# A change to a kernel

A Trainium2 kernel in raw Bass. Each change is traced through the code before it is run; then its result is given, and at the end why.

## The inputs

From the reference program:

~~~python
kernel_name = 'mk_vit_tower_d1_tok_img256_r4_7624f6'
~~~

The reference program's inputs, by name, type and shape:

~~~text
x: float32 [4, 64, 64, 64]
L0_tok_conv1_w: float32 [16, 64]
L0_tok_conv1_b: float32 [16]
L0_tok_bn_gamma: float32 [16]
L0_tok_bn_beta: float32 [16]
L0_tok_bn_mean: float32 [16]
L0_tok_bn_var: float32 [16]
L0_tok_conv2_w: float32 [9, 16]
L0_tok_conv2_b: float32 [9]
L0_attn_Wq: float32 [64, 64]
L0_attn_bq: float32 [64]
L0_attn_Wk: float32 [64, 64]
L0_attn_bk: float32 [64]
L0_attn_Wv: float32 [64, 64]
L0_attn_bv: float32 [64]
L0_attn_Wo: float32 [64, 64]
L0_attn_bo: float32 [64]
L0_ffn_gate_w: float32 [64, 8]
L0_ffn_gate_b: float32 [8]
L0_ffn_w1: float32 [8, 64, 256]
L0_ffn_b1: float32 [8, 256]
L0_ffn_w2: float32 [8, 256, 64]
L0_ffn_b2: float32 [8, 64]
~~~

## The kernel

This version passes the check below. Parts that the changes do not touch are left out, as marked.

~~~python
from contextlib import ExitStack
import numpy as np
import concourse.bass as bass
from concourse import mybir
F32 = mybir.dt.float32
F32R = mybir.dt.float32r
F16 = mybir.dt.float16
I32 = mybir.dt.int32
ALU = mybir.AluOpType
ACT = mybir.ActivationFunctionType
AX = mybir.AxisListType
P = 128
LN_EPS = 1e-5
BN_EPS = 1e-5
class Order:
    def __init__(self, eng, sem, base):
        self.eng, self.sem, self.base, self.n = eng, sem, base, 0
    def did(self, ins):
        ins.then_inc(self.sem, 1)
        self.n += 1
        return self.n
    def need(self, n):
        self.eng.wait_ge(self.sem, self.base + n)
    def then(self, ins):
        self.need(self.did(ins))
def tower(nc, x, conv1_w, conv1_b, bn_gamma, bn_beta, bn_mean, bn_var, conv2_w, conv2_b,
          Wq, bq, Wk, bk, Wv, bv, Wo, bo, gate_w, gate_b, w1, b1, w2, b2, out, slots_x):
    B, C, HH, WW = x.shape
    CR = conv1_w.shape[0]
    TAPS = conv2_w.shape[0]
    D = WW
    S = C * HH
    N = S // P
    RH = HH // 2
    E = gate_w.shape[1]
    F = w1.shape[2]
    CAP = -(-5 * B * S // (4 * E))
    GQ = 512
    G = S // GQ
    QT = GQ // P
    KC = S // 512
    STEPS = N // 2
    SCALE = float(D) ** -0.5
    LIFT = 8.0 * float(np.log(2.0)) / SCALE
    assert (B, C, HH, WW, CR, TAPS, E, F) == (4, 64, 64, 64, 16, 9, 8, 256)
    HALF = RH * WW
    PCH = HALF // 512
    FC = F // P
    CH = CAP // 512
    assert CH * 512 == CAP
    CENTER_FIRST = [4, 0, 1, 2, 3, 5, 6, 7, 8]
    FR = 20
    NOBODY = float(2 ** 20)
    LAG = 3
    MASK = LAG + 1
    PLAIN = ["", "", "", "aaa", "aaa", "aa", "a", "aaa", "aaa", "aa", "aaa", "aa", "aaa", "aaa", "aa", "aa", ""]
    RING = {
        "plain": PLAIN, "norm": PLAIN, "root": PLAIN, "last": [""] * 17,
        "taps": ["", "tt", "tt", "tt", "taa", "aaa", "ta", "aaa", "taa", "aaa", "aaa", "aaa", "aaa", "aaa", "aaa", "aaa", ""],
        "keys": ["", "", "k", "", "aaak", "aaa", "ak", "aaa", "aa", "k", "aaak", "aaa", "aak", "aaa", "ak", "aaa", "akaaaa"],
        "logits": ["", "", "", "", "aaal", "aaal", "aaal", "aaal", "aaal", "aaal", "aaal", "aaal", "aaa", "aaa", "aa", "", "c"],
    }
    BANK = {
# ... lines 64 to 69 left out
    RP = 4
    R32 = 4
    XR = CH
    BANK["norm"] = BANK["root"] = BANK["plain"]
    with ExitStack() as ctx:
        ctx.enter_context(nc.allow_non_contiguous_dma(reason="small weights, loaded once"))
        def sb(name, shape, dt=F32):
            return ctx.enter_context(nc.sbuf_tensor(name, shape, dt))
        def psum(name, shape):
            return ctx.enter_context(nc.psum_tensor(name, shape, F32))
        def sem(name):
            return ctx.enter_context(nc.semaphore(name))
# ... lines 82 to 85 left out
        ps_m = psum("ps_m", [P, 512])
        ident = sb("ident", [P, P])
        before = sb("before", [P, P])
# ... lines 89 to 95 left out
        wg = sb("wg", [P, D + 2])
# ... lines 97 to 116 left out
        y32 = sb("y32", [P, 512])
        tmp = sb("tmp", [P, 2, 8, WW])
# ... lines 119 to 133 left out
        live_q = sb("live_q", [65, GQ])
        live = sb("live", [65, 2, GQ])
# ... lines 136 to 140 left out
        oT = sb("oT", [P, GQ])
# ... lines 142 to 181 left out
        y_ready = sem("y_ready")
        s_tap = sem("s_tap")
# ... lines 184 to 202 left out
        a_used = sem("a_used")
        max_ready = sem("max_ready")
        mrow_full = sem("mrow_full")
        mrow_ready = sem("mrow_ready")
        s_full = sem("s_full")
        ph_ready = sem("ph_ready")
        pl_ready = sem("pl_ready")
        av_done = sem("av_done")
        oT_ready = sem("oT_ready")
        live_in = sem("live_in")
        post_full = sem("post_full")
        s_dve2 = sem("s_dve2")
        h_ready = sem("h_ready")
        lg_centred = sem("lg_centred")
        lg_exp = sem("lg_exp")
        s_dve3 = sem("s_dve3")
# ... lines 219 to 244 left out
        def wait_apart(eng, semaphore, value):
            eng.wait_ge(semaphore, value)
            eng.sem_inc(waits[eng.engine], 1)
        TAP_ENTRIES = PCH * TAPS
        KEY_ENTRIES = KC + QT * KC
        START = TAP_ENTRIES + KEY_ENTRIES
        count = {kind: len("".join(RING[kind])) for kind in RING}
        ROUND = 4 * count["taps"] + count["norm"] + count["root"] + count["keys"] + count["logits"]
# ... lines 253 to 280 left out
        def entries(kind, j):
            before_j = "".join(RING[kind][:j])
            for i, what in enumerate(RING[kind][j]):
                seen = before_j + RING[kind][j][:i]
                yield len(seen), what, seen.count(what)
        FILLS = E * CAP // (FR * P)
        N_CONST = 10 + 4 * 8 + 2 + 5
        ND1 = TAPS
# ... lines 289 to 291 left out
        ROUNDS = B + 1
# ... lines 293 to 320 left out
            def load_x(b):
                for half in range(2):
                    lo = 0 if half == 0 else RH - 1
                    sp.dma_start(
                        xh[half:P:2, 1 - half:RH + 2 - half, :],
                        x[bass.ds(b, 1), :, lo:lo + RH + 1, :].rearrange("a c r w -> (a c) r w")).then_inc(x_in, 16)
                    sp.dma_start(
                        xc[C * half:C * (half + 1), :],
                        x[bass.ds(b, 1), :, RH * half:RH * (half + 1), :].rearrange("a c r w -> (a c) (r w)"),
                    ).then_inc(x_in, 16)
            def store_h(b):
                wait_apart(sp, h_ready, G * (b + 1))
                sp.dma_start(out[bass.ds(b, 1)].rearrange("a (p n) d -> p (a n) d", p=P),
                             h[:, bass.ds(b % 2 * N, N), :]).then_inc(stored, 16)
                wait_apart(sp, stored, (b + 1) * 16)
                sp.sem_inc(h_free, 1)
# ... lines 337 to 366 left out
        def _(pool):
# ... lines 368 to 390 left out
            def put(at, rows):
                pool.indirect_dma_start(slots_x, bass.IndirectOffsetOnAxis(ap=at, axis=0),
                                        rows, None, bounds_check=E * CAP - 1,
                                        oob_is_err=False).then_inc(put_done, 16)
            PUT_AT = (1, 2, 4, 6, 8, 10, 12, 13)
# ... lines 396 to 412 left out
            def finish(base):
                wait_apart(pool, put_ready, B + 1)
                for n in range(N):
                    put(put_at[:, n:n + 1], xw[:, n, :])
# ... lines 417 to 432 left out
        def _(pe):
# ... lines 434 to 440 left out
            def q_product(t, g):
                for part in range(2):
                    mm = pe.matmul(ps_m[:], wq_p[:, part, :], xT[:, bass.ds(g * GQ, GQ)], start=(part == 0),
                                   stop=(part == 1))
                mm.then_inc(q_full, 1)
            def ring_free(base, p):
                if p >= 2:
                    pe.wait_ge(a_used, base + p - 1)
            def a_product(base, p, par, a):
                ring_free(base, p)
                qt, kc = a % QT, a // QT
                pe.matmul(ps_a[:, p % 2, :], q1[:, par, qt * P:(qt + 1) * P], kh[:, kc * 512:(kc + 1) * 512],
                          start=True, stop=True).then_inc(a_full, 1)
            def tap_product(base, p, par, k):
                ring_free(base, p)
                for part in range(2):
                    mm = pe.matmul(ps_a[:, p % 2, :], tapw[:, part, CENTER_FIRST[k], :, :], y[:, par, :],
                                   start=(part == 0), stop=(part == 1))
                mm.then_inc(a_full, 1)
            def k_product(base, p, im, c):
                ring_free(base, p)
                pe.wait_ge(xt_ready, KC * im + c + 1)
                for part in range(2):
                    mm = pe.matmul(ps_a[:, p % 2, :], wk_p[:, part, :], xT[:, c * 512:(c + 1) * 512],
                                   start=(part == 0), stop=(part == 1))
                mm.then_inc(a_full, 1)
            def logits_product(base, p, im, c):
                ring_free(base, p)
                pe.wait_ge(x2_ready, KC * im + c + 1)
                for n in range(4):
                    mm = pe.matmul(ps_a[:, p % 2, n * 2 * E:(n + 1) * 2 * E], y[:, c % 2, n * P:(n + 1) * P], gw_p[:],
                                   start=True, stop=True)
                mm.then_inc(a_full, 1)
            def count_product(base, p, im):
                ring_free(base, p)
                pe.wait_ge(cp_ready, im + 1)
                pe.matmul(ps_a[:, p % 2, 0:E], before[:], cum[:, 1, N - 1, :], start=True, stop=False)
                pe.matmul(ps_a[:, p % 2, 0:E], ones[:], carry[:], start=False, stop=True).then_inc(a_full, 1)
            def conv_product(im, i):
                pe.wait_ge(x_in, 64 * (im + 1))
                pe.matmul(ps_m[:], w1bd[:], xc[:, bass.ds(i * 512, 512)], start=True, stop=True).then_inc(conv1, 1)
            def transposed(c, full):
                for n in range(4):
                    mm = pe.transpose(ps_m[:, n * P:(n + 1) * P],
                                      xhl[:, 4 * c + n, :, :].rearrange("p t d -> p (t d)"), ident[:])
                mm.then_inc(full, 1)
            def max_rows(t):
                pe.wait_ge(max_ready, t + 1)
                pe.matmul(ps_m[D:D + QT, 0:P], rowmax[:], ident[:], start=True, stop=True).then_inc(mrow_full, 1)
            def start():
                pe.wait_ge(s_dset, 10)
                conv_product(0, 0)
                for i in range(PCH):
                    pe.wait_ge(y_ready, i + 1)
                    if i + 1 < PCH:
                        conv_product(0, i + 1)
                    for k in range(TAPS):
                        tap_product(0, i * TAPS + k, i % 2, k)
                pe.wait_ge(xn_ready, 1)
                transposed(0, xt_full)
                pe.wait_ge(xt_ready, 1)
                q_product(0, 0)
                pe.wait_ge(q_ready, 1)
                for c in range(KC):
                    if c >= 1:
                        pe.wait_ge(xt_ready, c + 1)
                    if c + 1 < KC:
                        transposed(c + 1, xt_full)
                    p = TAP_ENTRIES + c * (QT + 1)
                    k_product(0, p, 0, c)
                    pe.wait_ge(kh_ready, c + 1)
                    for i in range(QT):
                        a_product(0, p + 1 + i, 0, c * QT + i)
                max_rows(0)
            def weigh(t0, j, part, im=None):
                src, ready = ((ph, ph_ready), (pl, pl_ready))[part]
                if im is not None and j % 4 == 0 and part == 0:
                    pe.wait_ge(xs_ready, 4 * im + j // 4 + 1)
                pe.wait_ge(ready, t0 + j + 1)
                for i in range(2):
                    mm = pe.matmul(ps_o[:], xs[:, 2 * j + i, :], src[:, j % RP, i * 512:(i + 1) * 512],
                                   start=(j == 0 and i == 0 and part == 0), stop=(j == STEPS - 1 and i == 1 and part == 1))
                if part:
                    mm.then_inc(av_done, 1)
            def project(t):
                pe.wait_ge(live_in, t + 1)
                for qt in range(QT):
                    mm = pe.matmul(ps_m[:, qt * (D + 2):(qt + 1) * (D + 2)], oT[:, qt * P:(qt + 1) * P], wg[:],
                                   start=True, stop=True)
                mm.then_inc(post_full, 1)
            def bank(im, g, kind, j, before_it):
                what = BANK[kind][j]
                t = im * G + g
                if what == "conv":
                    pe.wait_ge(mrow_ready, t + 1)
                    conv_product(im + 1, g - 1)
                    return
                if before_it is None:
                    wait_apart(pe, mrow_ready, t + 1)
                elif before_it == "conv":
                    pe.wait_ge(y_ready, PCH * (im + 1) + g)
                elif before_it == "q":
                    wait_apart(pe, q_ready, t + 2)
                elif before_it == "post":
                    wait_apart(pe, h_ready, t)
                elif kind == "keys":
                    wait_apart(pe, xt_ready, KC * (im + 1) + int(before_it[1]) + 1)
                else:
                    wait_apart(pe, x2_ready, KC * (im - 1) + int(before_it[1]) + 1)
                if what == "q":
                    if kind == "keys":
                        pe.wait_ge(xt_ready, KC * (im + 1) + 1)
                    q_product(t + 1, 0 if kind == "keys" else g + 1)
                elif what == "post":
                    project(t - 1)
                elif kind == "keys":
                    if what == "T0":
                        wait_apart(pe, xn_ready, im + 2)
                    transposed(int(what[1]), xt_full)
                else:
                    if what in ("T0", "T6"):
                        wait_apart(pe, x2_split, 2 * (im - 1) + 1 + (what == "T6"))
                    transposed(int(what[1]), x2_full)
            def ring(im, g, par, kind, base, p, what, n):
                nxt = im + 1 if kind == "keys" else im
                if what == "a":
                    if n == 0:
                        pe.wait_ge(q_ready, im * G + g + 2)
                    if kind == "keys" and n % QT == 0:
                        pe.wait_ge(kh_ready, KC * nxt + n // QT + 1)
                    a_product(base, p, 1 - par, n)
                elif what == "t":
                    if n == 0:
                        pe.wait_ge(y_ready, PCH * (im + 1) + g)
                    tap_product(base, p, 1 - par, n)
                elif what == "k":
                    k_product(base, p, nxt, n)
                elif what == "l":
                    logits_product(base, p, im - 1, n)
                else:
                    count_product(base, p, im - 1)
            def group(im, g, par, kind, base, more):
                t0 = (im * G + g) * STEPS
                first = isinstance(g, int) and g == 0
                last_bank = None
                if -1 in BANK[kind]:
                    bank(im, g, kind, -1, None)
                    last_bank = BANK[kind][-1]
                for j in range(STEPS):
                    if j >= LAG:
                        lagged = (t0, j - LAG)
                    else:
                        lagged = None if first else (t0 - STEPS, STEPS - LAG + j)
                    pe.wait_ge(ph_ready, t0 + j - 1) if j >= 2 or not (first and kind == "plain") else None
                    if j == 0:
                        pe.wait_ge(mrow_ready, im * G + g + 1)
                    here = list(entries(kind, j))
                    for i in range(4):
                        if i < 2:
# ... lines 600 to 603 left out
                            if i == 1:
                                mm.then_inc(s_full, 1)
                        elif lagged is not None:
                            if j == LAG and i == 2 and not first:
                                pe.wait_ge(oT_ready, im * G + g)
                            weigh(*lagged, i - 2, im if first else None)
                        if i == 1 and j in BANK[kind] and not (BANK[kind][j] == "post" and kind == "plain" and first):
                            bank(im, g, kind, j, last_bank)
                            last_bank = BANK[kind][j]
                        if i < len(here):
                            p, what, n = here[i]
                            ring(im, g, par, kind, base, p, what, n)
                if kind == "keys":
                    for i, (p, what, n) in enumerate(entries(kind, STEPS)):
# ... lines 618 to 623 left out
                    for p, what, n in entries(kind, STEPS):
                        ring(im, g, par, kind, base, p, what, n)
            def finish(base):
                t0 = (B * G - 1) * STEPS
                for i in range(2 * LAG):
                    weigh(t0, STEPS - LAG + i // 2, i % 2)
                project(B * G - 1)
                for c in range(KC):
                    if c == 0:
                        pe.wait_ge(h_ready, B * G)
                        pe.wait_ge(x2_split, 2 * B - 1)
                    else:
                        pe.wait_ge(x2_ready, KC * (B - 1) + c)
                    if c == 6:
                        pe.wait_ge(x2_split, 2 * B)
                    transposed(c, x2_full)
                    if c >= 1:
                        logits_product(base, c - 1, B - 1, c - 1)
                logits_product(base, KC - 1, B - 1, KC - 1)
                count_product(base, KC, B - 1)
            stream(pe, start, group, finish)
            with pe.Fori(0, E // 2) as pair:
                def turn_in(c):
                    k = pair * (2 * CH) + c
                    wait_apart(pe, xmhl_ready, k + 1)
                    for i in range(4):
                        mm = pe.transpose(ps_a[:, c % 2, i * P:(i + 1) * P],
                                          xmhl[:, i, :, :].rearrange("p t d -> p (t d)"), ident[:])
                    mm.then_inc(xmT_full, 1)
                def hidden(c):
                    k = pair * (2 * CH) + c
                    if c % CH == 0:
                        pe.wait_ge(w_ready, pair * 2 + c // CH + 1)
                    pe.wait_ge(xmT_ready, k + 1)
                    for f in range(FC):
                        for part in range(2):
                            mm = pe.matmul(ps_s[:, 2 * (c % 2) + f, :], w1p[:, c // CH, part, f * P:(f + 1) * P],
                                           xmT[:, c % 2, :], start=(part == 0), stop=(part == 1))
                        mm.then_inc(hid_full, 1)
                def result(c):
                    k = pair * (2 * CH) + c
                    pe.wait_ge(hid_a, k + 1)
                    pe.wait_ge(hid_b, k + 1)
                    for f in range(FC):
                        mm = pe.matmul(ps_o[0:D, :], w2s[:, c // CH, f, :], hid[:, c % 2, f, :],
                                       start=(f == 0), stop=(f == 1))
                    mm.then_inc(yT_full, 1)
                def turn_out(c):
                    k = pair * (2 * CH) + c
                    wait_apart(pe, yT_ready, k + 1)
                    wait_apart(pe, ym_read, k + XR)
                    for i in range(4):
                        mm = pe.transpose(ps_m[:, i * D:(i + 1) * D], yT[c % 2][:, i * P:(i + 1) * P], ident[0:D, 0:D])
                    mm.then_inc(ym_full, 1)
                turn_in(0)
                for c in range(2 * CH):
# ... lines 680 to 687 left out
        def _(act):
# ... lines 689 to 694 left out
            def relu(im, i, par):
                act.wait_ge(conv1, PCH * im + i + 1)
                act.activation(y[:, par, :], ps_m[:], ACT.Relu,
                               bias=bn_bias[:], scale=bn_scale[:]).then_inc(y_high, 1)
            def root(nth, a, b):
                act.wait_ge(var_ready, nth + 1)
                act.activation(sd[:, a:b], var[:, a:b], ACT.Sqrt).then_inc(sd_ready, 1)
            def take_xT(im, c):
                act.wait_ge(xt_full, im * KC + c + 1)
                act.activation(xT[:, c * 512:(c + 1) * 512], ps_m[:], ACT.Copy).then_inc(xt_ready, 1)
            def take_x2(im, c, base, places):
                if c >= 2:
                    wait_apart(act, a_full, base + places[c - 2] + 1)
                act.wait_ge(x2_full, im * KC + c + 1)
                act.activation(y[:, c % 2, :], ps_m[:], ACT.Copy).then_inc(x2_ready, 1)
            def take_k(im, base, p, c):
                act.wait_ge(a_full, base + p + 1)
                act.activation(kh[:, c * 512:(c + 1) * 512], ps_a[:, p % 2, :], ACT.Identity,
                               bias=bk2[:]).then_inc(kh_ready, 1)
            def take_q(t, par):
                act.wait_ge(q_full, t + 1)
                act.activation(q2[0:D, par, :], ps_m[0:D, :], ACT.Identity, bias=bq2[0:D, :])
                act.activation(q1[:, par, :], ps_m[:], ACT.Identity, bias=bq2[:]).then_inc(qh_ready, 1)
            def take_o(t):
                act.wait_ge(av_done, (t + 1) * STEPS)
                act.activation(oT[:], ps_o[:], ACT.Copy).then_inc(oT_ready, 1)
            def exp_logits(im):
                act.wait_ge(lg_centred, im + 1)
                act.activation(lg_e, lg[:], ACT.Exp).then_inc(lg_exp, 1)
            def start():
                act.wait_ge(s_dset, 9)
                for i in range(PCH):
                    relu(0, i, i % 2)
                root(0, 0, N)
                take_xT(0, 0)
                take_q(0, 0)
                for c in range(KC):
                    if c + 1 < KC:
                        take_xT(0, c + 1)
                    take_k(0, 0, TAP_ENTRIES + c * (QT + 1), c)
            def bank(im, g, par, kind, j, base):
                what = BANK[kind][j]
                if what == "conv":
                    relu(im + 1, g - 1, 1 - par)
                elif what == "q":
                    take_q(im * G + g + 1, 1 - par)
                elif what != "post" and kind == "keys":
                    take_xT(im + 1, int(what[1]))
                elif what != "post":
                    take_x2(im - 1, int(what[1]), base,
                            [p for jj in range(STEPS) for p, w, _ in entries(kind, jj) if w == "l"])
# ... lines 746 to 777 left out
            def finish(base):
                take_o(B * G - 1)
                root(2 * B, N + 24, 2 * N)
                for c in range(KC):
                    take_x2(B - 1, c, base, list(range(KC)))
                exp_logits(B - 1)
            stream(act, start, group, finish)
            with act.Fori(0, E // 2) as pair:
                def take_xm(c):
                    act.wait_ge(xmT_full, pair * (2 * CH) + c + 1)
                    act.activation(xmT[:, c % 2, :], ps_a[:, c % 2, :], ACT.Copy).then_inc(xmT_ready, 1)
# ... lines 789 to 802 left out
        def _(dve):
# ... lines 804 to 850 left out
            dve.scalar_tensor_tensor(out=bn_bias[:], in0=bn_t[:, 3:4], scalar=bn_scale[:], in1=bn_raw[:, 2:3],
                                     op0=ALU.mult, op1=ALU.add).then_inc(s_dset, 1)
            dve.wait_ge(s_pset, 2)
            dve.tensor_copy(wg[:, 0:D], ps_m[:, 256:256 + D]).then_inc(s_dset, 1)
            dve.sem_inc(h_free, 1)
            def spread(v, n0, n1):
                return v.unsqueeze(2).to_broadcast([P, n1 - n0, D])
            def ln_place(which, n0, n1):
                return (xcen[:, n0:n1, :], xw[:, n0:n1, 0:D])[which]
            def ln_mean(order, im, which, n0, n1):
                src = h[:, bass.ds(im % 2 * N + n0, n1 - n0), :]
                order.then(dve.tensor_reduce(ln_s[:, which, 0, n0:n1], src, AX.X, ALU.add))
                order.then(dve.tensor_scalar(ln_s[:, which, 1, n0:n1], ln_s[:, which, 0, n0:n1], 1.0 / D, None, ALU.mult))
            def ln_centre(order, im, which, n0, n1):
                src = h[:, bass.ds(im % 2 * N + n0, n1 - n0), :]
                order.then(dve.tensor_tensor(ln_place(which, n0, n1), src, spread(ln_s[:, which, 1, n0:n1], n0, n1), ALU.subtract))
            def ln_squares(order, which, n0, n1):
                v = ln_place(which, n0, n1)
                if which == 0:
                    scratch = xhl[:, n0:n1, 0, :]
                else:
                    scratch = tmp[:].rearrange("p a r w -> p (a r) w")[:, 0:n1 - n0, :]
                order.then(dve.tensor_tensor(scratch, v, v, ALU.mult))
                order.then(dve.tensor_reduce(ln_q[:, which, n0:n1], scratch, AX.X, ALU.add))
                order.then(dve.tensor_scalar(var[:, which * N + n0:which * N + n1], ln_q[:, which, n0:n1], 1.0 / D, LN_EPS,
                                             ALU.mult, ALU.add))
            def ln_scale(order, which, n0, n1):
                v = ln_place(which, n0, n1)
                order.then(dve.reciprocal(ln_s[:, which, 2, n0:n1], sd[:, which * N + n0:which * N + n1]))
                order.then(dve.tensor_tensor(v, v, spread(ln_s[:, which, 2, n0:n1], n0, n1), ALU.mult))
            def ln_high(order, which, n0, n1):
                order.then(dve.tensor_copy(xhl[:, n0:n1, 0, :].bitcast(F32R), ln_place(which, n0, n1)))
            def ln_low(which, n0, n1, ready):
                dve.tensor_tensor(xhl[:, n0:n1, 1, :].bitcast(F32R), ln_place(which, n0, n1), xhl[:, n0:n1, 0, :],
                                  ALU.subtract).then_inc(ready, 1)
            ND_LN1, ND_LN2 = 9, 24
            def ln1(im, at):
                return Order(dve, s_ln1, im * ND_LN1 + at)
            def ln2(im, at):
                return Order(dve, s_ln2, im * ND_LN2 + at)
            def cast_xs(im, i):
                quarter = slice(8 * i, 8 * i + 8)
                order = Order(dve, s_cast, im * 4 + i)
                order.then(dve.tensor_copy(xs[:, quarter, 0:63], xcen[:, quarter, 0:63]))
                dve.tensor_tensor(xs[:, quarter, 65:128], xcen[:, quarter, 0:63], xs[:, quarter, 0:63],
                                  ALU.subtract).then_inc(xs_ready, 1)
            def low_y(im, i, par):
                dve.wait_ge(y_high, PCH * im + i + 1)
                order = Order(dve, s_tap, (im * PCH + i) * ND1)
                order.then(dve.tensor_scalar(y32[D:P, :], ps_m[D:P, :], bn_scale[D:P, :], bn_bias[D:P, :],
                                             ALU.mult, ALU.add))
                dve.scalar_tensor_tensor(out=y[D:P, par, :], in0=y32[D:P, :], scalar=0.0,
                                         in1=y[D:P, par, :].bitcast(F32),
                                         op0=ALU.max, op1=ALU.subtract).then_inc(y_ready, 1)
            def tap(im, i, base, p, kk):
                order = Order(dve, s_tap, (im * PCH + i) * ND1 + 1 + max(kk - 1, 0))
                mine = h[:, bass.ds(im % 2 * N + i * 8, 8), :]
                k = CENTER_FIRST[kk]
                dr, dc = k // 3, k % 3 - 1
                w0, w1_ = max(0, -dc), min(WW, WW - dc)
                wd = ps_a[:, p % 2, :].rearrange("p (r w) -> p r w", w=WW)[:, :, w0:w1_]
                src = xh[:, bass.ds(i * 8 + dr, 8), w0 + dc:w1_ + dc]
                if kk == 0:
                    dve.wait_ge(x_in, 64 * (im + 1))
                dve.wait_ge(a_full, base + p + 1)
                if kk == 0:
                    dve.tensor_tensor(mine, wd, src, ALU.mult).then_inc(a_used, 1)
                else:
                    dve.tensor_tensor(tmp[:, kk % 2, :, w0:w1_], wd, src, ALU.mult).then_inc(a_used, 1)
                    dve.wait_ge(a_used, base + p + 1)
                    order.then(dve.tensor_tensor(mine[:, :, w0:w1_], mine[:, :, w0:w1_],
                                                 tmp[:, kk % 2, :, w0:w1_], ALU.add))
                if kk == TAPS - 1:
                    dve.sem_inc(x_free, 1)
            def low_k(im, base, p, c):
                dve.wait_ge(kh_ready, KC * im + c + 1)
                dve.scalar_tensor_tensor(out=kl[0:D, c * 512:(c + 1) * 512], in0=ps_a[0:D, p % 2, :],
                                         scalar=bk2[0:D, :], in1=kh[0:D, c * 512:(c + 1) * 512].bitcast(F32),
                                         op0=ALU.add, op1=ALU.subtract).then_inc(a_used, 1)
            def reduce_a(base, p, a):
                dve.wait_ge(a_full, base + p + 1)
                dve.tensor_reduce(mx[:, a % QT, a // QT:a // QT + 1], ps_a[:, p % 2, :], AX.X, ALU.max).then_inc(a_used, 1)
            def whole_max(t, used):
                dve.wait_ge(a_used, used)
                dve.tensor_reduce(rowmax[:], mx[:], AX.X, ALU.max).then_inc(max_ready, 1)
            def take_max(t, par):
                dve.wait_ge(mrow_full, t + 1)
                dve.scalar_tensor_tensor(
                    out=q2[D:D + QT, par, :].rearrange("p (q c) -> p q c", q=QT),
                    in0=ps_m[D:D + QT, 0:P].unsqueeze(1).to_broadcast([QT, QT, P]), scalar=LIFT,
                    in1=own[D:D + QT, :, :], op0=ALU.subtract, op1=ALU.mult).then_inc(mrow_ready, 1)
            def low_q(t, par):
                dve.wait_ge(qh_ready, t + 1)
                dve.scalar_tensor_tensor(out=q1[D:P, par, :], in0=ps_m[D:P, :], scalar=bq2[D:P, :],
                                         in1=q1[D:P, par, :].bitcast(F32), op0=ALU.add, op1=ALU.subtract)
                dve.tensor_scalar(live_q[D:D + 1, :], ps_m[D:D + 1, :], bq2[D:D + 1, :], 0.0,
                                  ALU.add, ALU.not_equal).then_inc(q_ready, 1)
            def new_live(t, g, par):
                dve.wait_ge(q_ready, t + 1)
                dve.scalar_tensor_tensor(out=live[D:D + 1, par, :], in0=kh[D:D + 1, bass.ds(g * GQ, GQ)].bitcast(F32), scalar=0.0,
                                         in1=live_q[D:D + 1, :], op0=ALU.not_equal, op1=ALU.mult)
            def mask_row(t, par):
                dve.wait_ge(oT_ready, t + 1)
                dve.tensor_copy(oT[D:D + 1, :], live[D:D + 1, par, :]).then_inc(live_in, 1)
                dve.wait_ge(live_in, t + 1)
            def residual(im, g):
                order = Order(dve, s_dve2, (im * G + g) * ND2)
                mine = h[:, bass.ds(im % 2 * N + g * QT, QT), :]
                dve.wait_ge(post_full, im * G + g + 1)
                got_o = ps_m[:, 0:QT * (D + 2)].rearrange("p (q d) -> p q d", d=D + 2)
                order.then(dve.reciprocal(post[:, 0, :], got_o[:, :, D:D + 1].rearrange("p q a -> p (q a)")))
                order.then(dve.tensor_tensor(post[:, 1, :], post[:, 0, :],
                                             got_o[:, :, D + 1:D + 2].rearrange("p q a -> p (q a)"), ALU.mult))
                order.then(dve.tensor_tensor(att[:], got_o[:, :, 0:D],
                                             post[:, 1, :].unsqueeze(2).to_broadcast([P, QT, D]), ALU.mult))
                order.then(dve.tensor_tensor(att[:], att[:], bo_all[:].unsqueeze(1).to_broadcast([P, QT, D]), ALU.add))
                dve.tensor_tensor(mine, mine, att[:], ALU.add).then_inc(h_ready, 1)
                assert order.n == ND2
                wait_apart(dve, h_ready, im * G + g + 1)
            def over_e(v):
                return v.unsqueeze(2).to_broadcast([P, N, E])
            def over_n(v):
                return v.unsqueeze(1).to_broadcast([P, N, E])
            def take_logits(base, p, c):
                wait_apart(dve, a_full, base + p + 1)
                dve.tensor_reduce(lg[:, 4 * c:4 * c + 4, :], ps_a[:, p % 2, 0:8 * E].rearrange("p (n t e) -> p n e t", e=E, t=2),
                                  AX.X, ALU.add).then_inc(a_used, 1)
            def choose(im, used):
                order = Order(dve, s_dve3, im * ND3)
                wait_apart(dve, a_used, used)
                order.then(dve.tensor_tensor(lg[:], lg[:], over_n(gb_all[:]), ALU.add))
                order.then(dve.tensor_reduce(rt[:, 0, :], lg[:], AX.X, ALU.max))
                order.then(dve.tensor_tensor(oneh[:], lg[:], over_e(rt[:, 0, :]), ALU.is_equal))
                order.then(dve.tensor_tensor(oneh[:], oneh[:], over_n(e_down[:]), ALU.mult))
                order.then(dve.tensor_reduce(rt[:, 1, :], oneh[:], AX.X, ALU.max))
                dve.tensor_tensor(lg[:], lg[:], over_e(rt[:, 0, :]), ALU.subtract).then_inc(lg_centred, 1)
                order.then(dve.tensor_tensor(oneh[:], oneh[:], over_e(rt[:, 1, :]), ALU.is_equal))
                order.then(dve.tensor_copy(cum[:, 0, :, :], oneh[:]))
                src = 0
                for s in (1, 2, 4, 8, 16):
                    order.did(dve.tensor_copy(cum[:, 1 - src, 0:s, :], cum[:, src, 0:s, :]))
                    ins = dve.tensor_tensor(cum[:, 1 - src, s:N, :], cum[:, src, s:N, :], cum[:, src, 0:N - s, :], ALU.add)
                    src = 1 - src
                    if s < 16:
                        order.then(ins)
                    else:
                        ins.then_inc(cp_ready, 1)
                assert order.n == 16, order.n
            def places(im, base, p):
                order = Order(dve, s_dve3, im * ND3 + 16)
                wts = xw[:, :, D:D + 1].rearrange("p n a -> p (n a)")
                numbers = xw[:, :, D + 1:D + 2].rearrange("p n a -> p (n a)")
                wait_apart(dve, lg_exp, im + 1)
                order.then(dve.tensor_reduce(rt[:, 2, :], lg_e, AX.X, ALU.add))
                order.did(dve.reciprocal(rt[:, 3, :], rt[:, 2, :]))
                dve.wait_ge(a_full, base + p + 1)
                order.did(dve.tensor_tensor(carry[:], carry[:], cum[:, 1, N - 1, :], ALU.add))
                dve.tensor_copy(cbase[:], ps_a[:, p % 2, 0:E]).then_inc(a_used, 1)
                dve.wait_ge(a_used, base + p + 1)
                order.then(dve.tensor_tensor(cum[:, 0, :, :], cum[:, 1, :, :], over_n(cbase[:]), ALU.add))
                order.then(dve.tensor_tensor(cum[:, 0, :, :], cum[:, 0, :, :], oneh[:], ALU.mult))
                order.did(dve.tensor_reduce(rt[:, 4, :], cum[:, 0, :, :], AX.X, ALU.add))
                order.then(dve.tensor_tensor(oneh[:], oneh[:], over_n(e_base[:]), ALU.mult))
                order.then(dve.tensor_reduce(rt[:, 5, :], oneh[:], AX.X, ALU.add))
                order.then(dve.tensor_scalar(rt[:, 0, :], rt[:, 4, :], float(CAP), None, ALU.is_le))
                order.did(dve.tensor_tensor(wts, rt[:, 3, :], rt[:, 0, :], ALU.mult))
                order.did(dve.tensor_scalar(rt[:, 1, :], rt[:, 0, :], -4.0 * E * CAP, 4.0 * E * CAP, ALU.mult, ALU.add))
                order.did(dve.tensor_copy(numbers, token[:]))
                order.then(dve.tensor_scalar(rt[:, 2, :], rt[:, 4, :], -1.0, None, ALU.add))
                order.then(dve.tensor_tensor(rt[:, 2, :], rt[:, 2, :], rt[:, 5, :], ALU.add))
                order.did(dve.tensor_scalar(token[:], token[:], float(S), None, ALU.add))
                dve.tensor_tensor(put_at[:], rt[:, 2, :], rt[:, 1, :], ALU.add).then_inc(put_ready, 1)
                assert order.n == ND3 - 16, order.n
            def start():
                for i in range(PCH):
                    low_y(0, i, i % 2)
                    for kk in range(TAPS):
                        tap(0, i, 0, i * TAPS + kk, kk)
                dve.wait_ge(zero_out, 16 * FILLS)
                o = ln1(0, 0)
                ln_mean(o, 0, 0, 0, N)
                ln_centre(o, 0, 0, 0, N)
                ln_squares(o, 0, 0, N)
                dve.sem_inc(var_ready, 1)
                dve.wait_ge(sd_ready, 1)
                ln_scale(o, 0, 0, N)
                ln_high(o, 0, 0, N)
                ln_low(0, 0, N, xn_ready)
                assert o.n == ND_LN1, o.n
                low_q(0, 0)
                for c in range(KC):
                    p = TAP_ENTRIES + c * (QT + 1)
                    low_k(0, 0, p, c)
                    if c == 0:
                        new_live(0, 0, 0)
                    for i in range(QT):
                        reduce_a(0, p + 1 + i, c * QT + i)
                whole_max(0, START)
                take_max(0, 0)
                for i in range(4):
                    cast_xs(0, i)
# ... lines 1052 to 1101 left out
            def rest_var(im):
                ln_mean(ln2(im, 15), im, 1, 24, N)
                ln_centre(ln2(im, 17), im, 1, 24, N)
                ln_squares(ln2(im, 18), 1, 24, N)
                dve.sem_inc(var_ready, 1)
            def rest_scale(im):
                dve.wait_ge(sd_ready, 2 * im + 3)
                o = ln2(im, 21)
                ln_scale(o, 1, 24, N)
                ln_high(o, 1, 24, N)
                ln_low(1, 24, N, x2_split)
                assert 21 + o.n == ND_LN2, o.n
            def group(im, g, par, kind, base, more):
# ... lines 1115 to 1118 left out
                post_at = [j for j in BANK[kind] if BANK[kind][j] == "post"][0]
                if kind == "logits":
                    residual(im - 1, G - 1)
                if kind == "taps":
                    dve.wait_ge(h_free, im + 1)
                    low_y(im + 1, g - 1, 1 - par)
                def ring(p, what, n):
                    if what == "a":
                        reduce_a(base, p, n)
                    elif what == "t":
                        tap(im + 1, g - 1, base, p, n)
                    elif what == "k":
                        low_k(im + 1, base, p, n)
                    elif what == "l":
                        take_logits(base, p, n)
                for j in range(STEPS):
                    between(im, g, par, kind, more, j)
                    if j == q_at:
                        low_q(t + 1, 1 - par)
                        if first:
                            new_live(t + 1, g + 1, 1 - par)
                    if j == MASK and not first:
                        mask_row(t - 1, 1 - par)
                        if kind != "last":
                            new_live(t + 1, 0 if kind == "keys" else g + 1, 1 - par)
                    if j == post_at and not first:
                        residual(im, g - 1)
                    for p, what, n in entries(kind, j):
                        ring(p, what, n)
                if kind == "keys":
                    for p, what, n in entries(kind, STEPS):
                        ring(p, what, n)
                    mask_row(t, par)
                if kind == "last":
                    return
                whole_max(t + 1, base + count[kind] - (kind == "logits"))
                take_max(t + 1, 1 - par)
                if kind == "keys":
                    dve.wait_ge(av_done, (t + 1) * STEPS)
                    cast_xs(im + 1, 3)
                if kind == "logits":
                    choose(im - 1, base + count[kind] - 1)
                    places(im - 1, base, count[kind] - 1)
            def finish(base):
                mask_row(B * G - 1, 1)
                residual(B - 1, G - 1)
                rest_var(B - 1)
                rest_scale(B - 1)
                for c in range(KC):
                    take_logits(base, c, c)
                choose(B - 1, base + KC)
                places(B - 1, base, KC)
            stream(dve, start, group, finish)
            with dve.Fori(0, E // 2) as pair:
                order = Order(dve, s_dve4, pair * ND4)
                def parts(c):
                    k = pair * (2 * CH) + c
                    wait_apart(dve, xm_in[c % XR], (pair * 2 + c // XR + 1) * 16)
                    if c >= 1:
                        wait_apart(dve, xmT_full, k)
                    order.then(dve.tensor_copy(xmhl[:, :, 0, :].bitcast(F32R), xm[:, c % XR, :, 0:D]))
                    dve.tensor_tensor(xmhl[:, :, 1, :].bitcast(F32R), xm[:, c % XR, :, 0:D], xmhl[:, :, 0, :],
                                      ALU.subtract).then_inc(xmhl_ready, 1)
                def to_add(c):
# ... lines 1183 to 1187 left out
                    dve.tensor_tensor(rows, ps_m[:, 0:4 * D].rearrange("p (a d) -> p a d", d=D),
                                      xm[:, c % XR, :, D:D + 1].to_broadcast([P, 4, D]), ALU.mult).then_inc(ym_read, 1)
                    dve.wait_ge(ym_read, k + 1 + XR)
                    order.then(dve.tensor_scalar(yscr, rows, 0.0, None, ALU.min))
# ... lines 1192 to 1197 left out
                for c in range(2 * CH):
# ... lines 1199 to 1207 left out
                    dve.tensor_scalar(hid[:, c % 2, 1, :], ps_s[:, 2 * (c % 2) + 1, :],
                                      b1c[:, bass.ds(e, 1), 1:2].rearrange("p a b -> p (a b)"), 0.0,
                                      ALU.add, ALU.max).then_inc(hid_b, 1)
                    if c + 1 < 2 * CH:
                        parts(c + 1)
# ... lines 1213 to 1216 left out
_INS = ['x', 'L0_tok_conv1_w', 'L0_tok_conv1_b', 'L0_tok_bn_gamma', 'L0_tok_bn_beta', 'L0_tok_bn_mean',
# ... lines 1218 to 1220 left out
def kernel(**inputs):
# ... lines 1222 to 1225 left out
    for name in _INS:
        a = np.ascontiguousarray(inputs[name])
        arrays[f"in_{name}"] = a
        args.append(nc.dram_tensor(f"in_{name}", a.shape, mybir.dt.from_np(a.dtype), kind="ExternalInput").ap())
    b, c, hh, ww = inputs['x'].shape
    slots = -(-5 * b * c * hh // 4)
    args.append(nc.dram_tensor("out_0", (b, c * hh, ww), F32, kind="ExternalOutput").ap())
    args.append(nc.dram_tensor("slots_x", (slots, ww + 2), F32).ap())
# ... lines 1234 to 1237 left out
~~~

## The check

Each version is built for the chip and then run in the instruction-level simulator with its race detector on. The run must end, and the outputs must be finite and agree with the reference within bounds. A version can fail by a data race, a semaphore race, a deadlock, NaN or inf, wrong values, a read of memory that it has not written, or a refusal by the build. The simulator fills memory that was never written with NaN and refuses most reads of bytes that still belong to an earlier tile.

## Change 1, to the kernel above

~~~diff
--- before.py
+++ after.py
@@ -52,7 +52,6 @@
     FR = 20
     NOBODY = float(2 ** 20)
     LAG = 3
-    MASK = LAG + 1
     PLAIN = ["", "", "", "aaa", "aaa", "aa", "a", "aaa", "aaa", "aa", "aaa", "aa", "aaa", "aaa", "aa", "aa", ""]
     RING = {
         "plain": PLAIN, "norm": PLAIN, "root": PLAIN, "last": [""] * 17,
@@ -209,7 +208,7 @@
         pl_ready = sem("pl_ready")
         av_done = sem("av_done")
         oT_ready = sem("oT_ready")
-        live_in = sem("live_in")
+        live_ready = sem("live_ready")
         post_full = sem("post_full")
         s_dve2 = sem("s_dve2")
         h_ready = sem("h_ready")
@@ -522,13 +521,13 @@
                                    start=(j == 0 and i == 0 and part == 0), stop=(j == STEPS - 1 and i == 1 and part == 1))
                 if part:
                     mm.then_inc(av_done, 1)
-            def project(t):
-                pe.wait_ge(live_in, t + 1)
+            def project(t, par):
                 for qt in range(QT):
-                    mm = pe.matmul(ps_m[:, qt * (D + 2):(qt + 1) * (D + 2)], oT[:, qt * P:(qt + 1) * P], wg[:],
-                                   start=True, stop=True)
+                    dst = ps_m[:, qt * (D + 2):(qt + 1) * (D + 2)]
+                    pe.matmul(dst, oT[:, qt * P:(qt + 1) * P], wg[:], start=True, stop=False)
+                    mm = pe.matmul(dst, live[D:D + 1, par, qt * P:(qt + 1) * P], wg[D:D + 1, :], start=False, stop=True)
                 mm.then_inc(post_full, 1)
-            def bank(im, g, kind, j, before_it):
+            def bank(im, g, par, kind, j, before_it):
                 what = BANK[kind][j]
                 t = im * G + g
                 if what == "conv":
@@ -552,7 +551,9 @@
                         pe.wait_ge(xt_ready, KC * (im + 1) + 1)
                     q_product(t + 1, 0 if kind == "keys" else g + 1)
                 elif what == "post":
-                    project(t - 1)
+                    wait_apart(pe, live_ready, t)
+                    wait_apart(pe, oT_ready, t)
+                    project(t - 1, 1 - par)
                 elif kind == "keys":
                     if what == "T0":
                         wait_apart(pe, xn_ready, im + 2)
@@ -584,7 +585,7 @@
                 first = isinstance(g, int) and g == 0
                 last_bank = None
                 if -1 in BANK[kind]:
-                    bank(im, g, kind, -1, None)
+                    bank(im, g, par, kind, -1, None)
                     last_bank = BANK[kind][-1]
                 for j in range(STEPS):
                     if j >= LAG:
@@ -608,7 +609,7 @@
                                 pe.wait_ge(oT_ready, im * G + g)
                             weigh(*lagged, i - 2, im if first else None)
                         if i == 1 and j in BANK[kind] and not (BANK[kind][j] == "post" and kind == "plain" and first):
-                            bank(im, g, kind, j, last_bank)
+                            bank(im, g, par, kind, j, last_bank)
                             last_bank = BANK[kind][j]
                         if i < len(here):
                             p, what, n = here[i]
@@ -627,7 +628,10 @@
                 t0 = (B * G - 1) * STEPS
                 for i in range(2 * LAG):
                     weigh(t0, STEPS - LAG + i // 2, i % 2)
-                project(B * G - 1)
+                pe.wait_ge(h_ready, B * G - 1)
+                pe.wait_ge(live_ready, B * G)
+                pe.wait_ge(oT_ready, B * G)
+                project(B * G - 1, 1)
                 for c in range(KC):
                     if c == 0:
                         pe.wait_ge(h_ready, B * G)
@@ -902,12 +906,15 @@
                 dve.scalar_tensor_tensor(out=y[D:P, par, :], in0=y32[D:P, :], scalar=0.0,
                                          in1=y[D:P, par, :].bitcast(F32),
                                          op0=ALU.max, op1=ALU.subtract).then_inc(y_ready, 1)
-            def tap(im, i, base, p, kk):
-                order = Order(dve, s_tap, (im * PCH + i) * ND1 + 1 + max(kk - 1, 0))
+            products = (tmp[:, 0, :, :], tmp[:, 1, :, :], y32[:].rearrange("p (r w) -> p r w", w=WW))
+            def tap_columns(kk):
+                dc = CENTER_FIRST[kk] % 3 - 1
+                return max(0, -dc), min(WW, WW - dc)
+            def tap(im, i, base, p, kk, entry_before=None):
                 mine = h[:, bass.ds(im % 2 * N + i * 8, 8), :]
                 k = CENTER_FIRST[kk]
                 dr, dc = k // 3, k % 3 - 1
-                w0, w1_ = max(0, -dc), min(WW, WW - dc)
+                w0, w1_ = tap_columns(kk)
                 wd = ps_a[:, p % 2, :].rearrange("p (r w) -> p r w", w=WW)[:, :, w0:w1_]
                 src = xh[:, bass.ds(i * 8 + dr, 8), w0 + dc:w1_ + dc]
                 if kk == 0:
@@ -916,12 +923,27 @@
                 if kk == 0:
                     dve.tensor_tensor(mine, wd, src, ALU.mult).then_inc(a_used, 1)
                 else:
-                    dve.tensor_tensor(tmp[:, kk % 2, :, w0:w1_], wd, src, ALU.mult).then_inc(a_used, 1)
-                    dve.wait_ge(a_used, base + p + 1)
-                    order.then(dve.tensor_tensor(mine[:, :, w0:w1_], mine[:, :, w0:w1_],
-                                                 tmp[:, kk % 2, :, w0:w1_], ALU.add))
+                    if kk == 2:
+                        dve.wait_ge(y_ready, PCH * im + i + 1)
+                    if kk >= 4:
+                        Order(dve, s_tap, (im * PCH + i) * ND1 + 1).need(kk - 3)
+                    dve.tensor_tensor(products[kk % 3][:, :, w0:w1_], wd, src, ALU.mult).then_inc(a_used, 1)
+                if kk >= 2:
+                    add_tap(im, i, kk - 1, entry_before)
                 if kk == TAPS - 1:
+                    add_tap(im, i, kk, base + p + 1)
+                    order = Order(dve, s_tap, (im * PCH + i) * ND1)
+                    order.need(ND1)
                     dve.sem_inc(x_free, 1)
+                return base + p + 1
+            def add_tap(im, i, kk, used):
+                w0, w1_ = tap_columns(kk)
+                mine = h[:, bass.ds(im % 2 * N + i * 8, 8), w0:w1_]
+                order = Order(dve, s_tap, (im * PCH + i) * ND1 + 1 + kk - 1)
+                dve.wait_ge(a_used, used)
+                if kk >= 2:
+                    order.need(0)
+                order.did(dve.tensor_tensor(mine, mine, products[kk % 3][:, :, w0:w1_], ALU.add))
             def low_k(im, base, p, c):
                 dve.wait_ge(kh_ready, KC * im + c + 1)
                 dve.scalar_tensor_tensor(out=kl[0:D, c * 512:(c + 1) * 512], in0=ps_a[0:D, p % 2, :],
@@ -948,11 +970,7 @@
             def new_live(t, g, par):
                 dve.wait_ge(q_ready, t + 1)
                 dve.scalar_tensor_tensor(out=live[D:D + 1, par, :], in0=kh[D:D + 1, bass.ds(g * GQ, GQ)].bitcast(F32), scalar=0.0,
-                                         in1=live_q[D:D + 1, :], op0=ALU.not_equal, op1=ALU.mult)
-            def mask_row(t, par):
-                dve.wait_ge(oT_ready, t + 1)
-                dve.tensor_copy(oT[D:D + 1, :], live[D:D + 1, par, :]).then_inc(live_in, 1)
-                dve.wait_ge(live_in, t + 1)
+                                         in1=live_q[D:D + 1, :], op0=ALU.not_equal, op1=ALU.mult).then_inc(live_ready, 1)
             def residual(im, g):
                 order = Order(dve, s_dve2, (im * G + g) * ND2)
                 mine = h[:, bass.ds(im % 2 * N + g * QT, QT), :]
@@ -1024,8 +1042,9 @@
             def start():
                 for i in range(PCH):
                     low_y(0, i, i % 2)
+                    entry = None
                     for kk in range(TAPS):
-                        tap(0, i, 0, i * TAPS + kk, kk)
+                        entry = tap(0, i, 0, i * TAPS + kk, kk, entry)
                 dve.wait_ge(zero_out, 16 * FILLS)
                 o = ln1(0, 0)
                 ln_mean(o, 0, 0, 0, N)
@@ -1122,11 +1141,12 @@
                 if kind == "taps":
                     dve.wait_ge(h_free, im + 1)
                     low_y(im + 1, g - 1, 1 - par)
+                tap_entry = [None]
                 def ring(p, what, n):
                     if what == "a":
                         reduce_a(base, p, n)
                     elif what == "t":
-                        tap(im + 1, g - 1, base, p, n)
+                        tap_entry[0] = tap(im + 1, g - 1, base, p, n, tap_entry[0])
                     elif what == "k":
                         low_k(im + 1, base, p, n)
                     elif what == "l":
@@ -1137,18 +1157,15 @@
                         low_q(t + 1, 1 - par)
                         if first:
                             new_live(t + 1, g + 1, 1 - par)
-                    if j == MASK and not first:
-                        mask_row(t - 1, 1 - par)
+                    if j == post_at and not first:
+                        residual(im, g - 1)
                         if kind != "last":
                             new_live(t + 1, 0 if kind == "keys" else g + 1, 1 - par)
-                    if j == post_at and not first:
-                        residual(im, g - 1)
                     for p, what, n in entries(kind, j):
                         ring(p, what, n)
                 if kind == "keys":
                     for p, what, n in entries(kind, STEPS):
                         ring(p, what, n)
-                    mask_row(t, par)
                 if kind == "last":
                     return
                 whole_max(t + 1, base + count[kind] - (kind == "logits"))
@@ -1160,7 +1177,6 @@
                     choose(im - 1, base + count[kind] - 1)
                     places(im - 1, base, count[kind] - 1)
             def finish(base):
-                mask_row(B * G - 1, 1)
                 residual(B - 1, G - 1)
                 rest_var(B - 1)
                 rest_scale(B - 1)
~~~

### Trace

1. Diff, in order.
 - `MASK` goes.
 - Semaphore `live_in` becomes `live_ready`.
 - `project(t, par)` drops its wait and adds a K=1 matmul per `qt` from `live` and `wg[D:D+1, :]` into `ps_m`.
 - `bank` takes `par`; its post branch waits on `live_ready` and `oT_ready`.
 - PE `finish` gains waits on `h_ready`, `live_ready`, `oT_ready`.
 - `tap` rotates three product buffers (`tmp[:, 0]`, `tmp[:, 1]`, `y32`) and delays each add by one tap, counted on `s_tap`.
 - `new_live` increments `live_ready`.
 - `mask_row` and its calls go.
 - `new_live` moves from j = 4 to `post_at`, after `residual`.

2. Shapes: S = 4096, G = 8, PCH = 4, KC = 8, STEPS = 16, ND1 = 9. The parity of t equals that of g.

3. New matmul legality. `live[D:D+1, par, qt*P:...]` is [1,128] at partition 64, and `wg[D:D+1, :]` is [1,66] at partition 64, both F32. Output is 128 partitions by 66 columns; four groups take 264 of 512 columns of one bank. Start partition 64 is an allowed row position.
 The first matmul of each `qt` starts the group and the second adds with `start=False`. The next `qt` clears bits of the whole bank, but the earlier group is already closed and its data remains. The Trainium skill's PSUM page says only bits are cleared, so all four results stand.

4. Do the two matmuls collide as different row tiles? The first uses all 128 rows and the second uses the strip at row 64, inside the first. They are not disjoint row tiles running side by side, and the TensorE page says matmuls start and complete in program order. The remaining doubt is small.

5. What does `oT` row 64 hold now? `take_o` copies all of `ps_o`, so row 64 is the sum over `xs[:, :, 64]`. Previously it was replaced by the live row. `cast_xs` writes columns 0:63 and 65:128 only; columns 63 and 64 are set in left-out lines. If column 64 is zero, the K=1 matmul gives exactly the old live contribution. The reserved gap between high and low parts fits a zero column, but the deciding line is not printed, so this stays a residual risk of wrong values.

6. `live_ready` counts. `new_live(0)` in `start` gives 1. Group t issues `new_live(t+1)`, giving t+2. `project(t-1)` waits for `live_ready >= t`, which means `new_live(t-1)` is done. At t = 1 it waits for 1; at t = 10 for 10; `finish` waits for 32, reached in group 30 since "last" (t = 31) issues none. Slot: `1 - par` in group t is (t-1)%2, and `finish` uses 1 for t = 31. These match.

7. Overwrite of `live` while PE reads it. `new_live(t+1)` writes slot `1 - par`, read by `project(t-1)`. In non-first groups it follows `residual(im, g-1)`, which waits `post_full >= t`; that is incremented by the last matmul of `project(t-1)`. In the logits group, `residual(im-1, G-1)` runs at the top, before `q_at`. In group 0 of image 0, slot 1 has no earlier reader. The `post_full` wait closes it.

8. Is `new_live` at `post_at` too early for `kh` in the keys group? It needs chunk 0 of the next image, produced at j = 2 with `low_k` waiting `kh_ready`. In the passing code DVE did `mask_row` at j = 4 and PE's post waited on it, so a `post_at` below 4 would have stopped DVE in `residual`. Thus `post_at >= 4`, after j = 2. Likewise the old `new_live` at 4 waited `q_ready` t+2, from `low_q` at `q_at`, so `q_at <= 4 <= post_at`. No self-wait arises.

9. Reads of `kh` before it is overwritten: DVE's last old-image read is `new_live` in the group before keys. Later `reduce_a` increments of `a_used`, then `whole_max` and `mrow_ready`, follow it on DVE; PE's k product and ACT's `take_k` depend on those.

10. Waits removed with `mask_row`: `oT_ready >= t+1` and `live_in`. Post now waits `oT_ready >= t` on PE, covering the read of `oT`. Overwriting `oT` by `take_o(t)` needs `av_done` from weighs issued after `project(t-1)` on PE, so it is ordered.

11. `ps_o` at an image change. `weigh` at j = LAG waits `oT_ready` only when not first. For the logits group the old order came through `mask_row(t, par)` before `take_max`. Now PE has the post branch's `wait_apart(pe, oT_ready, t)`. Is it before i = 2 of j = 3? The ring has "l" at j = 4 with T0 before it, and T0 needs h from `residual`, which needs post. With T0, its ACT copy and post all preceding j = 4, and banks issued at i == 1, post falls no later than j = 3, i = 1. The new wait therefore precedes the first `start=True` into `ps_o`. `BANK` itself is left out.

12. `ps_m` in `finish`: `h_ready >= 31` says `residual` of t = 30 has read the bank. `oT_ready >= 32` needs `take_o(31)`, fed by the six weighs before it. No cycle: DVE waits only on `post_full` there.

13. Tap counters, base X = 9(im*4+i). `low_y` makes X+1. `add_tap(1)` has no need(0), but waits `a_used` past tap 1, which also covers tap 0's write of `mine`. `add_tap(2)` waits X+2, true after add 1. `add_tap(8)` waits X+8, after add 7. The end needs X+9: 1 + 8 adds. Exact.

14. Product reuse. kk = 4 uses slot 1 and waits X+2, the completion of add 1. kk = 5 uses slot 2 and waits X+3, add 2. kk = 8 waits X+6, add 5. kk = 1, 2, 3 reuse slots last read in the previous chunk, closed by need(9). `y32` at kk = 2 is also `low_y` scratch; `y_ready >= 4*im+i+1` closes that read. The next `low_y` follows need(9).

15. RAW of a product: `entry_before` is base+p+1 of the previous tap, so entries of other kinds between them only raise `a_used` further. `tap_entry` starts as None, and kk = 0 and 1 do not use it.

16. A product now stays in `tmp` across `between`. `ln_squares` with `which == 1` also uses `tmp`. `between` is left out; the printed image-end work (`rest_var`) is not inside the tap run. ln2 work in a tap group could overwrite a pending product; nothing printed shows it.

17. Weighing: all counts, slots and replaced waits close, as far as the printed lines show. The riskiest new access is PE's read of `live`, closed by `post_full` in `residual` before `new_live`. Residual doubts are `xs` column 64 and `between` using `tmp`, either giving wrong values. The forecast is a pass.

Verdict before the run: it passes the check (chance of passing: 77 in 100).

### Result

The version passed the check.

## Why change 1 passed

A near version failed with a data race:

~~~text
PsumBankConflict: PSUM bank conflict (core 0): PE WRITE(ps_m) and the earlier DVE READ(ps_m) both use PSUM bank 7, partitions 0-31, and nothing orders them: the earlier instruction is DVE instruction #2002 and engine PE is only synchronized with DVE instructions through #1999.
Prior Instruction I-11173 : DVE TensorTensor wait:S[s_dve2]>=122 out=[dt.float32@att_set:[[256, 128], [1, 256]]] in=[dt.float32@ps_m_set:[[512, 128], [66, 4], [1, 64]], dt.float32@post_set+4:[[8, 128], [1, 4], [0, 64]]] op=AluOpType.mult  update:S[s_dve2]++1
[cut]
~~~

From that version to this one:

~~~diff
--- before.py
+++ after.py
@@ -629,4 +629,5 @@
                 for i in range(2 * LAG):
                     weigh(t0, STEPS - LAG + i // 2, i % 2)
+                pe.wait_ge(h_ready, B * G - 1)
                 pe.wait_ge(live_ready, B * G)
                 pe.wait_ge(oT_ready, B * G)
~~~

The tightest place is the tail of PE `finish`, where `project(B * G - 1, 1)` overwrites `ps_m` while DVE may still be in the last in-loop `residual`.

The old `project` waited on `live_in`. DVE's `mask_row(B * G - 1, 1)` raised it after that `residual` in program order, and after its semaphore waits. Neither replacement wait carries that order. `live_ready` reaches 32 through `new_live(31)` in the group before, since the "last" kind issues none. `oT_ready` is raised by ACT.

The near version lacks only `pe.wait_ge(h_ready, B * G - 1)`. Its message names the pair: a PE write of `ps_m` against DVE #2002. That instruction is the `att` multiply reading `[66, 4], [1, 64]` with wait `s_dve2>=122`. `residual` counts four ordered steps per group, and 4·30 + 2 = 122, so it is the third instruction of `residual` for t = 30. PE knew DVE only through #1999.

The restored wait needs `h_ready` at 31. The fifth instruction of that `residual` raises it after its reads of the bank, so the write is ordered. Inside the loop, each post bank follows a wait for the previous user of `ps_m`. The rule is the checker's PSUM bank rule in the message, and the Trainium skill's PSUM page states the same hazard.

On a chip. No chip run of this version is shown, and a pass in the simulator leaves that open.

The trace in hindsight. The forecast was right. Step 12 decided it: `h_ready >= 31` covers the t = 30 reads of `ps_m`. Step 17 instead named the `live` read as riskiest.

Step 11 is false in "T0 needs h from `residual`". T0 turns rows 0 to 3, and `x2_split`'s second part begins at row 24, while the last group's residual writes rows 28 to 31. The place still follows: in logits, the "a" entry at j = 4 waits for `q_ready`, and DVE's `low_q` comes after its opening `residual`. So post comes before j = 4, at j = 3, i = 1 at the latest. The logits group is a first group, so `lagged` is None for j < 3 and its first weigh is at j = 3, i = 2, after post's `oT_ready` wait.

Steps 5, 11 and 16 rested on left-out lines. The pass settles, for the simulator, column 64 of `xs` and the pending product in `tmp`.

To carry over. When a wait on one engine's late increment is replaced by waits on earlier or other-engine increments, list every access the old wait also ordered, such as PSUM bank reads. Check the epilogue apart from the loop.
